# A change to a kernel

A Trainium2 kernel in raw Bass. Each change is traced through the code before it is run; then its result is given, and at the end why.

## The inputs

The reference program's inputs, by name, type and shape:

~~~text
x: float32 [625, 768]
src: int32 [10625]
dst: int32 [10625]
edge_type_3: int32 [10625]
edge_type_34: int32 [10625]
node_type_3: int32 [625]
L0_gnn_W_rel: float32 [34, 768, 768]
L0_gnn_W_root: float32 [768, 768]
L0_gnn_b_rgcn: float32 [768]
L0_gnn_W_gcn: float32 [768, 768]
L0_gnn_b_gcn: float32 [768]
L1_gnn_W1: float32 [768, 768]
L1_gnn_b1: float32 [768]
L1_gnn_W2: float32 [768, 768]
L1_gnn_b2: float32 [768]
L2_gnn_node_emb: float32 [3, 128]
L2_gnn_w_rel1: float32 [3, 896, 896]
L2_gnn_w_root1: float32 [896, 896]
L2_gnn_b1: float32 [896]
L2_gnn_w_rel2: float32 [3, 896, 768]
L2_gnn_w_root2: float32 [896, 768]
L2_gnn_b2: float32 [768]
L2_gnn_w_rel3: float32 [3, 768, 768]
L2_gnn_w_root3: float32 [768, 768]
L2_gnn_b3: float32 [768]
L3_gnn_W: float32 [768, 768]
L3_gnn_b: float32 [768]
~~~

## The kernel

This version passes the check below. Parts that the changes do not touch are left out, as marked.

~~~python
from collections import namedtuple
from contextlib import ExitStack
import concourse.bass as bass
from concourse import mybir
ALU = mybir.AluOpType
ACT = mybir.ActivationFunctionType
AX_X = mybir.AxisListType.X
F32 = mybir.dt.float32
F32R = mybir.dt.float32r
F16 = mybir.dt.float16
I32 = mybir.dt.int32
U16 = mybir.dt.uint16
N = 625
NT = 5
NP = N // NT
NPC = NP + 1
NC = NT * NPC
BANK = 512
PART = (NC // 4 * 2 + 2, NC - NC // 4 * 2 - 2)
LEFT = BANK - PART[0]
# ... lines 21 to 23 left out
EP = 125
EC = E // EP
SLOT = 128
LOT = 6
UNIT = 3
UNIT_COLS = UNIT * SLOT
# ... lines 30 to 49 left out
def row_statistics(v, stats, x, k):
    half = x.shape[2] // 2
# ... lines 52 to 54 left out
def row_scales(v, then, dve, inverted, rooted, count, moments, stats, var, rstd, tmp, tiles):
    at = slice(tiles[0], tiles[-1] + 1)
# ... lines 57 to 61 left out
    dve.wait_ge(rooted, count)
    newton_rsqrt(v, then, rstd[:, at], var[:, at], tmp[:, at])
def load_rows(nc, block, sem, source, h, parts, dinv, adj_all, a, ones_f, ones):
# ... lines 65 to 76 left out
    def _(sp):
        rows = source.rearrange("(k p) f -> p k f", p=NP)
        for f in range(fc):
            for part in (slice(0, 112), slice(112, NP)):
                sp.dma_start(chunk(h[part], f), chunk(rows[part], f)).then_inc(loaded[f], 16)
    @block.gpsimd
    def _(pool):
        nc.gpsimd.memset(ones_f[:], 1.0).then_inc(ones_ready, 1)
        pool.wait_ge(ones_ready, 1)
        nc.gpsimd.tensor_copy(ones[:], ones_f[:]).then_inc(ones_ready, 1)
# ... lines 87 to 95 left out
    def _(dve):
# ... lines 97 to 102 left out
        for f in range(fc):
# ... lines 104 to 106 left out
            v.tensor_tensor(chunk(h_lo, f), chunk(h, f), chunk(h_hi, f).bitcast(F32), ALU.subtract).then_inc(split, 1)
# ... lines 108 to 112 left out
def layer_buffers(nc, tag, ctx, width, out_width, mean, relations):
    fc = width // 128
    made = {}
    def sb(name, shape, dt):
        made[name] = ctx.enter_context(nc.sbuf_tensor(f"{tag}_{name}", shape, dt))
    if mean:
        sb("a_raw", [NP, NT, NC], U16)
        sb("ones", [NP, 2], F32R)
# ... lines 121 to 133 left out
    made["ps_g"] = ctx.enter_context(nc.psum_tensor(f"{tag}_ps_g", [128, 2, 2 * BANK], F32))
# ... lines 135 to 138 left out
def layer(nc, block, sem, buffers, index, before, tag, h, parts, a, width, out_width, bias, w_rel, relations,
# ... lines 140 to 143 left out
    half = out_width // 2
# ... lines 145 to 151 left out
    if mean:
        a_raw, ones, inv_rows = (buffers[name] for name in ("a_raw", "ones", "inv_rows"))
# ... lines 154 to 188 left out
    def _(sp):
# ... lines 190 to 203 left out
        if mean:
            with sp.Fori(0, relations) as r:
                sp.wait_ge(a_ready, r + 1)
                sp.dma_start(a_raw[:].rearrange("p k (a c) -> p (k a) c", a=2),
                             adj[bass.ds(r * NT, NT)].rearrange("k a p c -> p (k a) c")).then_inc(a_loaded, 16)
# ... lines 209 to 217 left out
    def _(act):
# ... lines 219 to 223 left out
        def chunk(s, f, to, source, uses, which, k):
            weights(s, f, uses)
            act.wait_ge(which, k)
            nc.scalar.copy(to, source).then_inc(g_hi_ready, 1)
# ... lines 228 to 265 left out
    def _(dve):
        v = nc.vector
        chain = [0]
        def then(ins):
            chain[0] += 1
            ins.then_inc(step, 1)
            dve.wait_ge(step, chain[0])
        def w_low(s, f):
            dve.wait_ge(w_hi_ready, s * fc + f + 1)
            v.tensor_tensor(w_lo[:, f, :], w_raw[:, f % ring, :], w_hi[:, f, :].bitcast(F32),
                            ALU.subtract).then_inc(w_ready, 1)
        def g_low(s, f, source, only=lambda cols: cols):
            dve.wait_ge(g_hi_ready, s * fc + f + 1)
            v.tensor_tensor(only(g_lo[:, f, :]), only(source), only(g_hi[:, f, :].bitcast(F32)),
                            ALU.subtract).then_inc(g_ready, 1)
        def take(s, first, last, relation=None):
            for d in range(NT):
                dve.wait_ge(o_summed, s * NT + d + 1)
                ps = ps_o[0:NP, d % 2, :, 0:half]
                to = (x if into_x else h)[:, d, 0:out_width].rearrange("p (a o) -> p a o", a=2)
# ... lines 286 to 290 left out
                v.scalar_tensor_tensor(to, ps, by, base, ALU.mult, ALU.add).then_inc(o_taken, 1)
# ... lines 292 to 294 left out
        def finish(d):
            rows = h[:, d, 0:out_width]
            if x is None:
                if relu:
# ... lines 299 to 301 left out
                    v.tensor_tensor(h_lo[:, d, 0:out_width], rows, h_hi[:, d, 0:out_width].bitcast(F32),
                                    ALU.subtract).then_inc(rows_split, 1)
# ... lines 304 to 331 left out
        def lower_parts(group):
            for d in group:
                dve.wait_ge(hi_ready, d + 1)
                v.scalar_tensor_tensor(h_lo[:, d, 0:out_width], h[:, d, 0:out_width], 0.0,
                                       h_hi[:, d, 0:out_width].bitcast(F32), ALU.max, ALU.subtract).then_inc(rows_split, 1)
# ... lines 337 to 376 left out
    def _(pe):
        t = nc.tensor
        def products(s):
            for d in range(NT):
# ... lines 381 to 384 left out
                for a_half in range(2):
                    cols = slice(a_half * half, (a_half + 1) * half)
                    for f in range(fc):
# ... lines 388 to 394 left out
                        mm = t.matmul(out, g_lo[:, f, rows], w_hi[:, f, cols], start=False, stop=(f == fc - 1))
                mm.then_inc(o_summed, 1)
        def wait_rows(k):
            pe.wait_ge(rows_split_before, k + 1)
        def over_edges(s):
            for f in range(fc):
# ... lines 401 to 407 left out
                for k in range(NT):
                    if not mean and f == 0 and index > 0:
                        wait_rows(k)
                    for part, rows in enumerate((h_hi, h_lo)):
                        for p in range(2):
                            at, cols = (LEFT, slice(0, PART[0])) if p == 0 else (BANK, slice(PART[0], NC))
                            mm = t.matmul(ps_g[:, buf, at:at + PART[p]], rows[:, k, f * 128:(f + 1) * 128],
                                          a[:, k, cols], start=(k == 0 and part == 0),
                                          stop=(k == NT - 1 and part == 1))
                mm.then_inc(g_summed, 1)
        if root:
            for f in range(fc):
                if f >= 2:
                    pe.wait_ge(g_ready, f - 1)
                for d in range(NT):
# ... lines 423 to 425 left out
                    mm = t.transpose(ps_g[:, f % 2, at:at + NP], h[:, d, f * 128:(f + 1) * 128], ident[0:NP, 0:NP])
                mm.then_inc(g_summed, 1)
            products(0)
        if mean:
            with pe.Fori(0, relations) as r:
                pe.wait_ge(a_ready, r + 2)
                if count_rows:
                    pe.wait_ge(g_ready, step_of(r) * fc)
                    for d in range(NT):
                        for k in range(NT):
                            mm = t.matmul(ps_g[0:NP, 1, 2 * d:2 * d + 2], a[:, k, column(d):column(d) + NP], ones[:],
                                          start=(k == 0), stop=(k == NT - 1))
                    mm.then_inc(rows_counted, 1)
# ... lines 439 to 451 left out
def prepare(nc, tag, types, units, src, dst, etype, x_dram, w_root, bias, w_first, x, h, ident, slot_dst, src_index,
            row_index, row_inv, plan, dinv, rows, sums, spare_rows, node_rows, list_rows, list_now,
# ... lines 454 to 456 left out
    half = width // 2
    tiles = UNIT * units
    chunk = 17
    group = tiles // 6
    per = BANK // EC
    rank_banks = -(-types // per)
    row_cols = 3 * UNIT
    per_row = BANK // row_cols
    part_units = units // 2
    lot_slots = UNIT * SLOT
    absent = 4 * SLOT - 1
# ... lines 468 to 470 left out
    with ExitStack() as ctx:
        def sb(name, shape, dt):
            return ctx.enter_context(nc.sbuf_tensor(f"{tag}_{name}", shape, dt))
        sem = semaphores(nc, tag, ctx)
        raw = sb("raw", [EP, 3, EC], I32)
        key = sb("key", [EP, EC], F16)
        loads = sb("loads", [EP, 2, EC], F16)
        loads_by = sb("loads_by", [EP, 2, EC, SLOT_RUN], F16)
        iota = sb("iota", [SLOT, tiles], F16)
        rank_iota = sb("rank_iota", [SLOT, SLOT], F16)
        ones = sb("ones", [SLOT, SLOT], F16)
        lower = sb("lower", [EP, EP], F16)
        upto = sb("upto", [types, types], F16)
        earlier = sb("earlier", [EC, EC], F16)
        diagonal = sb("diagonal", [types, types], F16)
        ident16 = sb("ident16", [SLOT, SLOT], F16)
        zeros = sb("zeros", [1, 1], F32)
        node_col = sb("node_col", [NP, NT], F32)
        spare = sb("spare", [SLOT, UNIT], F32)
        empty_rows = sb("empty_rows", [SLOT, 128], F32)
        early = sb("early", [SLOT, 6 * types * EC], F16)
        is_key = early[0:EP, 0:types * EC].rearrange("p (k c) -> p k c", c=EC)
        offsets = early[0:EC, types * EC:2 * types * EC].rearrange("p (k c) -> p k c", c=EC)
        diagonal_keys = early[0:types, 2 * types * EC:3 * types * EC].rearrange("p (k c) -> p k c", c=EC)
        bases = early[0:types, 3 * types * EC:4 * types * EC].rearrange("p (k c) -> p k c", c=EC)
        key_iota = early[0:EP, 4 * types * EC:5 * types * EC].rearrange("p (k c) -> p k c", c=EC)
        earlier_keys = early[0:EC, 5 * types * EC:6 * types * EC].rearrange("p (k c) -> p k c", c=EC)
        place = early[0:EP, 4 * types * EC:6 * types * EC].bitcast(F32)
        late = 2 * SLOT * part_units
        is_rank = early[0:NP, 0:late].rearrange("p (b s u) -> p b s u", b=2, u=part_units)
        rank_iotas = early[0:NP, late:late + SLOT * part_units].rearrange("p (s u) -> p s u", u=part_units)
        node_iota = early[:, 6 * types * EC - SLOT * group:6 * types * EC].rearrange("p (s t) -> p s t", t=group)
# ... lines 503 to 517 left out
        tile_flat = sb("is_tile", [SLOT, 2 * tiles * chunk], F16)
        at_slot = slot_flat[0:EP].rearrange("p (b i c s) -> p b i c s", b=2, i=2, c=chunk)
        is_tile = tile_flat[0:EP].rearrange("p (b c t) -> p b c t", b=2, c=chunk)
        node_tile_i = sb("node_tile_i", [SLOT, tiles], I32)
        node_tile = sb("node_tile", [SLOT, tiles], F16)
# ... lines 523 to 529 stand in the diff
        rank_i = sb("rank_i", [NP, NT, units], I32)
        rank_lo = sb("rank_lo", [NP, NT, units], F16)
        rank_hi = sb("rank_hi", [NP, NT, units], F16)
        third_iota = sb("third_iota", [NP, NT, UNIT, units], F16)
# ... lines 534 to 536 left out
        load = early[0:NP, 6 * types * EC - SLOT * group:6 * types * EC - SLOT * group + NT * 3 * tiles]\
# ... lines 538 to 557 left out
        bank = ctx.enter_context(nc.psum_tensor(f"{tag}_ps", [SLOT, 8, BANK], F32))
        sums_bank, small_bank = 6, 7
        ps_rank = bank[0:EP, 0:rank_banks, 0:per * EC]
        ps_tile = bank[0:EC, sums_bank, 0:2 * types].rearrange("p (k a) -> p k a", a=2)
        ps_total = bank[0:types, small_bank, 0:2]
        ps_end = bank[0:types, small_bank, 2:4]
        ps_lots = bank[0:2, small_bank, 4:6]
# ... lines 565 to 573 stand in the diff
        def ps_count_rows(k):
# ... lines 575 to 580 stand in the diff
        ends_loaded = sem("ends_loaded")
        x_loaded = [sem(f"x_loaded{k}") for k in range(NT)]
        root_loaded = sem("root_loaded")
        bias_stored = sem("bias_stored")
# ... lines 585 to 616 left out
        present_ready = sem("present_ready")
        count_ready = sem("count_ready")
# ... lines 619 to 644 left out
        def _(sp):
# ... lines 646 to 650 left out
            sp.dma_start(sums, bias.unsqueeze(0).broadcast_to([N, width])).then_inc(bias_stored, 16)
# ... lines 652 to 663 left out
        def _(pool):
            g = nc.gpsimd
            def count_up(to, pattern, base=0, channel=0):
                g.iota(to, pattern, base=base, channel_multiplier=channel,
                       allow_small_or_imprecise_dtypes=True).then_inc(consts_ready, 1)
            def keep(to, op, pattern, fill):
                g.affine_select(out=to, in_=to, compare_op=op, fill=fill, base=0, pattern=pattern, channel_multiplier=-1)\
                    .then_inc(consts_ready, 1)
            count_up(iota[:], [[1, tiles]])
            g.memset(ones[:], 1.0).then_inc(consts_ready, 1)
            g.memset(lower[:], 1.0).then_inc(consts_ready, 1)
            g.memset(earlier[:], 1.0).then_inc(consts_ready, 1)
            g.memset(diagonal[:], 0.0).then_inc(consts_ready, 1)
            g.memset(upto[:], 1.0).then_inc(consts_ready, 1)
            pool.wait_ge(consts_ready, 6)
            keep(lower[:], ALU.is_gt, [[1, EP]], 0.0)
            keep(earlier[:], ALU.is_gt, [[1, EC]], 0.0)
            keep(diagonal[:], ALU.not_equal, [[1, types]], 1.0)
            keep(upto[:], ALU.is_ge, [[1, types]], 0.0)
            g.memset(ident[:], 0.0).then_inc(consts_ready, 1)
            g.memset(empty_rows[:], 0.0).then_inc(consts_ready, 1)
            g.memset(zeros[:], 0.0).then_inc(consts_ready, 1)
            count_up(rank_iota[:], [[1, SLOT]], base=-absent)
# ... lines 687 to 690 left out
            keep(ident[:], ALU.not_equal, [[1, SLOT]], 1.0)
            pool.wait_ge(sources_ready, 1)
            pool.wait_ge(rows_stored, 32)
            for j in range(UNIT):
                g.indirect_dma_start(out=e_raw[:, j, :], out_offset=None, in_=rows,
                                     in_offset=bass.IndirectOffsetOnAxis(ap=src_index[:, j:j + 1], axis=0))\
                    .then_inc(first_gathered, 16)
            pool.wait_ge(bias_stored, 16)
            for d in range(NT - 1):
                pool.wait_ge(o_taken, 2 * d + 2)
                g.indirect_dma_start(out=sums, in_=h[:, d, 0:width], in_offset=None, compute_op=ALU.add,
                                     out_offset=bass.IndirectOffsetOnAxis(ap=node_rows[:, d:d + 1], axis=0))\
# ... lines 703 to 706 left out
        def _(act):
# ... lines 708 to 725 left out
            for f in range(fc):
                act.wait_ge(turned, f + 1)
                s.copy(root_g[:, f, 0:4 * NP], bank[:, 2 * (f % 2), 0:4 * NP])
                s.copy(root_g[:, f, 4 * NP:N], bank[:, 2 * (f % 2) + 1, 0:NP]).then_inc(root_g_ready, 1)
# ... lines 730 to 732 left out
            def take(n):
                act.wait_ge(o_summed, n + 1)
                s.copy(h[:, n // 2, n % 2 * half:(n % 2 + 1) * half], bank[0:NP, 4 + n % 2, 0:half]).then_inc(o_taken, 1)
# ... lines 736 to 750 left out
            s.copy(count_rows[:, 4 * NP:N], bank[0:units, 1, 0:NP]).then_inc(count_rows_ready, 1)
# ... lines 752 to 756 left out
        def _(dve):
            v = nc.vector
            chain = [0]
            def then(ins):
                chain[0] += 1
                ins.then_inc(step, 1)
                dve.wait_ge(step, chain[0])
# ... lines 764 to 790 left out
            v.tensor_scalar(bases, diagonal_keys, base[:, 0:1], float(lot_slots), ALU.mult, ALU.mult).then_inc(bases_ready, 1)
# ... lines 792 to 800 left out
            for b0, b1 in ((0, 3), (3, rank_banks - 1), (rank_banks - 1, rank_banks)):
                dve.wait_ge(ranked, b1)
                k0, k1 = b0 * per, min(types, b1 * per)
                cols = (k1 - k0) * EC // (b1 - b0)
# ... lines 805 to 808 left out
            v.engine_nop().then_inc(placed, 1)
# ... lines 810 to 824 left out
            def slots_of_chunk(n):
# ... lines 826 to 840 left out
                v.engine_nop().then_inc(chunk_ready, 1)
            dve.wait_ge(types_summed, 1)
            then(v.tensor_scalar(type_row[:], ps_type, float(types - 1), None, ALU.min))
            then(v.tensor_scalar(type_col[:], ps_type_col[:, 0:1], float(types - 1), None, ALU.min))
# ... lines 845 to 852 left out
            then(v.scalar_tensor_tensor(node_of[:], node_tile_i[:], -float(NP), ps_dst, ALU.mult, ALU.add))
            then(v.tensor_copy(node_tile[:], node_tile_i[:]))
            v.tensor_scalar(slot_dst[:, 0:tiles], ps_dst, 0.5, None, ALU.max)
            for k in range(NT):
                ins = v.tensor_scalar(in_tile[:, k, :], node_tile[:], float(k), None, ALU.is_equal)
            then(ins)
            dve.wait_ge(node_iota_ready, 1)
            for n in range(tiles // group):
                if n >= 2:
                    dve.wait_ge(nodes_used, n - 1)
                v.tensor_tensor(is_node[:, n % 2], node_iota,
# ... lines 864 to 876 stand in the diff
            dve.wait_ge(rank_iota_ready, 3)
            def is_rank_of(i):
                k, at = i // 2, slice(i % 2 * part_units, (i % 2 + 1) * part_units)
                if i >= 2:
# ... lines 881 to 889 left out
            then(v.tensor_scalar(third[:], ps_distinct, float(TWO), None, ALU.is_gt))
# ... lines 891 to 894 left out
            then(v.tensor_reduce(deg[:], count[:], AX_X, ALU.add))
# ... lines 896 to 898 left out
            then(v.tensor_scalar(whole_i[:], ps_whole, 1.0 / SLOT, -whole, ALU.mult, ALU.add))
            then(v.scalar_tensor_tensor(whole_lo[:], whole_i[:], -float(SLOT), ps_whole, ALU.mult, ALU.add))
            then(v.tensor_scalar(whole_hi[:], whole_i[:], float(SLOT), None, ALU.mult))
            v.tensor_tensor(load[:, :, 1], in_third, over_thirds(whole_hi), ALU.mult)
            then(v.tensor_tensor(load[:, :, 2], in_third, over_thirds(whole_lo), ALU.mult))
            v.engine_nop().then_inc(loads_ready, 1)
# ... lines 905 to 917 left out
            v.engine_nop().then_inc(list_ready, 1)
# ... lines 919 to 942 left out
        def _(pe):
            t = nc.tensor
            def keys_of(b):
                return slice(b * per, min(types, (b + 1) * per))
            def ranks(b):
                return bank[0:EP, b, 0:(keys_of(b).stop - keys_of(b).start) * EC]
            def turn(f):
# ... lines 950 to 953 left out
                for d in range(NT):
                    mm = t.transpose(ps_turned(f, d), h[:, d, f * 128:(f + 1) * 128], ident[0:NP, 0:NP])
                mm.then_inc(turned, 1)
            done = [0]
            def root(count):
                for i in range(done[0], done[0] + count):
                    n, f = i // fc, i % fc
                    cols = slice(n % 2 * half, (n % 2 + 1) * half)
                    out = bank[0:NP, 4 + n % 2, 0:half]
# ... lines 963 to 967 left out
                    mm = t.matmul(out, root_g[:, f, n // 2 * NP:(n // 2 + 1) * NP], root_w[:, f, cols],
                                  start=(f == 0), stop=(f == fc - 1))
                    if f == fc - 1:
                        mm.then_inc(o_summed, 1)
                done[0] += count
            def slots(n):
                pe.wait_ge(chunk_ready, n + 1)
                for c in range(chunk):
                    for i in range(2):
                        mm = t.matmul(ps_slot[:, i, 0:tiles], at_slot[:, n % 2, i, c, :], is_tile[:, n % 2, c, :],
                                      start=(n == 0 and c == 0 and i == 0),
                                      stop=(n == EC // chunk - 1 and c == chunk - 1), skip_group_check=True)
                mm.then_inc(chunk_used, 1)
            def counts(n):
                pe.wait_ge(nodes_ready, n + 1)
# ... lines 983 to 990 stand in the diff
                k = i // 2
                for n in range(part_units):
                    u = i % 2 * part_units + n
                    mm = t.matmul(ps_row(u), is_rank[:, i % 2, :, n], load[:, k, :, :, u],
                                  start=(k == 0 and u % per_row == 0), stop=(k == NT - 1 and u in (per_row - 1, units - 1)),
                                  skip_group_check=True)
                mm.then_inc(ranks_used, 1)
            pe.wait_ge(consts_ready, 2)
            for i in range(WARM):
                t.matmul(bank[:, small_bank, 0:4 * SLOT].rearrange("p (a s) -> p a s", a=4), ones[:],
                         ones[:].unsqueeze(1).broadcast_to([SLOT, 4, SLOT]), start=True, stop=True, skip_group_check=True)
            pe.wait_ge(consts_ready, 10)
            pe.wait_ge(keys_ready, 1)
            for k in range(types):
                mm = t.matmul(ps_tile[:, k, :], is_key[:, k, :], ones[0:EP, 0:2], start=True, stop=True, skip_group_check=True)
            mm.then_inc(tiles_summed, 1)
            pe.wait_ge(sums_copied, 1)
            t.matmul(ps_total, tile_sums[:, :, 0], ones[0:EC, 0:2], start=True, stop=True, skip_group_check=True)\
                .then_inc(totalled, 1)
            for b in range(rank_banks):
                t.matmul(ranks(b), lower[:], early[0:EP, keys_of(b).start * EC:keys_of(b).stop * EC],
                         start=True, stop=False, skip_group_check=True)
            pe.wait_ge(lots_ready, 1)
            t.matmul(ps_end, upto[:], lots[:], start=True, stop=True, skip_group_check=True)
            t.matmul(ps_lots, ones[0:types, 0:2], lots[:], start=True, stop=True, skip_group_check=True)\
                .then_inc(lots_summed, 1)
            pe.wait_ge(offsets_ready, 1)
            for b in range(rank_banks):
                t.matmul(ranks(b), ones[0:EC, 0:EP], offsets[:, keys_of(b), :].rearrange("p k c -> p (k c)"),
                         start=False, stop=False, skip_group_check=True)
            pe.wait_ge(bases_ready, 1)
            for b in range(rank_banks):
                t.matmul(ranks(b), ones[0:types, 0:EP], bases[:, keys_of(b), :].rearrange("p k c -> p (k c)"),
                         start=False, stop=True, skip_group_check=True).then_inc(ranked, 1)
            pe.wait_ge(behind_ready, 1)
            t.matmul(ps_type, ones[0:types, 0:units], behind[:], start=True, stop=True, skip_group_check=True)
            t.matmul(ps_type_col, behind[:], ones[0:types, 0:2], start=True, stop=True, skip_group_check=True)\
# ... lines 1028 to 1032 left out
            for n in range(EC // chunk):
                slots(n)
                root(4 if n < EC // chunk - 1 else 6)
            for n in range(tiles // group):
                counts(n)
# ... lines 1038 to 1051 stand in the diff
            pe.wait_ge(iotas_ready, 1)
            pe.wait_ge(root_g_ready, fc)
            for k in range(NT):
                mm = t.matmul(ps_count_rows(k), count[:, k, :], ident16[0:NP, 0:NP], start=True, stop=True,
                              skip_group_check=True)
            mm.then_inc(counts_turned, 1)
            root(5)
            pe.wait_ge(count_rows_ready, 1)
            for k in range(NT):
                mm = t.matmul(ps_whole[:, k, :], count_rows[:, k * NP:(k + 1) * NP], same_type[:], start=True, stop=True,
                              skip_group_check=True)
            mm.then_inc(whole_summed, 1)
# ... lines 1064 to 1072 left out
            t.matmul(ps_first, ones[:], first_list[:].rearrange("p t s -> p (t s)"), start=True, stop=True)\
                .then_inc(first_spread, 1)
            root(10 * fc - done[0])
HALF = NC // 2
# ... lines 1077 to 1081 left out
def add_means(nc, tag, units, w_rel, rows, sums, plan, src_index, slot_dst, row_index, row_inv, targets, node_rows, list_rows,
# ... lines 1083 to 1085 left out
    half = width // 2
# ... lines 1087 to 1094 left out
    with ExitStack() as ctx:
        def sb(name, shape, dt):
            return ctx.enter_context(nc.sbuf_tensor(f"{tag}_{name}", shape, dt))
# ... lines 1098 to 1100 left out
        pick = sb("pick", [SLOT, UNIT, UNIT_COLS], F32R)
# ... lines 1102 to 1108 left out
        bank = ctx.enter_context(nc.psum_tensor(f"{tag}_ps", [SLOT, 8, BANK], F32))
# ... lines 1110 to 1118 left out
        ones = sb("ones", [EP, EP], F16)
        lower = sb("lower", [EP, EP], F16)
# ... lines 1121 to 1125 left out
        rank = sb("rank", [EP, EC], F32)
# ... lines 1127 to 1151 left out
        before = sb("before", [EP, keys], F32)
# ... lines 1153 to 1197 left out
        def count(eng):
# ... lines 1199 to 1201 left out
        def unit(u):
            return nc.s_assert_within(u, 0, units - 2, skip_runtime_bounds_check_because="units - 1 bounds their number")
        def key_number(k):
            return nc.s_assert_within(k, 0, keys - 1, skip_runtime_bounds_check_because="two keys for each of key_units units")
# ... lines 1206 to 1219 left out
        def tile_number(a):
            return nc.s_assert_within(a, 0, 2 * NT - 1, skip_runtime_bounds_check_because="two halves for each of NT tiles")
        def has_third(eng, u):
            return eng.value_load(plan[0:1, 1, bass.ds(u, 1)], min_val=0, max_val=1)
        def if_third(eng, third, body):
            with eng.If(third):
# ... lines 1226 to 1231 stand in the diff
            per = per_bank(tiles)
            to = bank[:, 3 + i - 2, :] if is_spare(i) else ps_g[:, i % 2, :]
            return to[:, 0:per * tiles * SLOT].rearrange("p (c s) -> p c s", c=per)
        def is_spare(i):
# ... lines 1236 to 1239 left out
        def _(sp):
            def load(u, first):
                kind = sp.value_load(plan[0:1, 0, bass.ds(u, 1)], min_val=0, max_val=w_rel.shape[0] - 1)
                if first:
                    sp.sem_inc(list_loaded, 16)
                else:
                    sp.wait_ge(picked, u)
                    sp.dma_start(list_now[:], targets[bass.ds(u, 1), :].broadcast_to([SLOT, UNIT_COLS]))\
                        .then_inc(list_loaded, 16)
                for f in range(fc):
                    if first:
# ... lines 1251 to 1253 left out
                    sp.dma_start(w_raw[:, f, :], w_rel[bass.ds(kind, 1), f * 128:(f + 1) * 128, :].rearrange("a f o -> f (a o)"))\
# ... lines 1255 to 1269 left out
            with sp.Fori(1, count_passes(sp)) as n:
                p = pass_number(n)
                again_keys = keys_again(sp)
                with sp.Fori(0, kinds_again(sp)) as kind:
                    with sp.Fori(0, tiles_again(sp)) as m:
                        k = key_number(2 * NT * kind + m)
                        sp.wait_ge(key_copied, keys * p + k + 2)
                        sp.dma_start(halves[bass.ds(k, 1), :, :].rearrange("a p c -> p (a c)"),
                                     cnt[:, bass.ds(k, 1), :].rearrange("p a c -> p (a c)")).then_inc(adj_stored, 16)
# ... lines 1279 to 1281 left out
        def _(pool):
# ... lines 1283 to 1285 left out
            def gather(u, n):
                nc.gpsimd.tensor_copy(src_now[:], src_index[:, bass.ds(UNIT * u, UNIT)]).then_inc(index_ready, 1)
# ... lines 1288 to 1292 left out
            def scatter(u, n, third):
                nc.gpsimd.tensor_copy(row_now[:], row_index[:, bass.ds(UNIT * u, UNIT)]).then_inc(index_ready, 1)
# ... lines 1295 to 1321 left out
            nc.gpsimd.memset(ones[:], 1.0).then_inc(consts_ready, 1)
            nc.gpsimd.memset(lower[:], 1.0).then_inc(consts_ready, 1)
# ... lines 1324 to 1409 left out
        def _(dve):
            v = nc.vector
            chain = [0]
            def then(ins):
                chain[0] += 1
                ins.then_inc(step, 1)
                dve.wait_ge(step, chain[0])
# ... lines 1417 to 1434 left out
            def running_counts():
# ... lines 1436 to 1438 left out
                v.tensor_tensor(part_cnt[:, 1:keys], ends[:, 1:keys], ends[:, 0:keys - 1], ALU.subtract).then_inc(counted, 1)
# ... lines 1440 to 1477 left out
            def embeddings():
# ... lines 1479 to 1483 left out
                for t in range(emb_count):
                    for k in range(NT):
                        to = second.h[:, k, width:width + emb_dim]
# ... lines 1487 to 1513 left out
            def take_lists(p):
                dve.wait_ge(lists_summed, p + 1)
                v.tensor_scalar(slot_src2[:], ps_b[:, 0:tiles2], 1.0, None, ALU.subtract).then_inc(lists_taken, 1)
                v.tensor_scalar(slot_dst2[:], ps_b[:, tiles2:2 * tiles2], 1.0, None, ALU.subtract).then_inc(lists_taken, 1)
                dve.wait_ge(lists_taken, 2 * p + 2)
                dve.sem_inc(waited, 1)
            def key_onehots(k, b, before=0):
                dve.wait_ge(key_counted, k + before + 1)
                at = slot_src2[:, bass.ds(LOTS * k, LOTS)]
                v.tensor_tensor(is_src[:, b], node_iotas[:], at.unsqueeze(1).broadcast_to([SLOT, NP, LOTS]), ALU.is_equal)
                for j in range(LOTS):
                    ins = v.tensor_scalar(is_dst[:, b, j, :], node_iota[:], slot_dst2[:, bass.ds(LOTS * k + j, 1)], None,
                                          ALU.is_equal)
                ins.then_inc(onehots_ready, 1)
# ... lines 1528 to 1534 stand in the diff
                dve.wait_ge(e_hi_ready, UNIT * u + j + 1)
                v.tensor_tensor(e_lo[:, j, :], e_raw[:, j, :], e_hi[:, j, :].bitcast(F32), ALU.subtract)\
                    .then_inc(e_ready, 1)
            def split_w(u, f):
                dve.wait_ge(w_hi_ready, fc * u + f + 1)
                v.tensor_tensor(w_lo[:, f, :], w_raw[:, f, :], w_hi[:, f, :].bitcast(F32), ALU.subtract)\
                    .then_inc(w_ready, 1)
            def one_unit(u, beside=None, more=True):
                third = has_third(dve, u)
                def split_g(tiles):
                    per = per_bank(tiles)
                    for f in range(0, fc, per):
                        dve.wait_ge(g_hi_ready, fc * u + f + per)
                        at = slice(0, tiles * SLOT)
                        v.tensor_tensor(g_lo[:, f:f + per, at], sums_in_bank(f // per, tiles),
                                        g_hi[:, f:f + per, at].bitcast(F32), ALU.subtract).then_inc(g_ready, per)
# ... lines 1551 to 1562 left out
            v.engine_nop().then_inc(g_ready, 2)
# ... lines 1564 to 1593 left out
            with dve.Fori(1, count_passes(dve)) as n:
# ... lines 1595 to 1610 left out
                with dve.Fori(0, kinds_again(dve)) as kind:
                    with dve.Fori(0, tiles_again(dve)) as n:
# ... lines 1613 to 1615 left out
                        for whole, i in ((half_rows, tile_number(n)), (cnt, k)):
                            at = whole[:, bass.ds(i, 1), :].rearrange("p a c -> p (a c)")
# ... lines 1618 to 1622 left out
        def _(pe):
            t = nc.tensor
            def columns(n, before=0, where=first_rows):
                is_slot, is_tile = where
                pe.wait_ge(columns_ready, n + before + 1)
                for c in range(COLUMNS):
                    mm = t.matmul(ps_b[:, 0:2 * tiles2], is_slot[:, c, :], is_tile[:, c, :, :],
                                  start=False, stop=False, skip_group_check=True)
                mm.then_inc(columns_used, 1)
            def count_key(k, b, before=0):
                pe.wait_ge(key_copied, k + before + 1)
                pe.wait_ge(onehots_ready, k + before + 1)
                for j in range(LOTS):
                    mm = t.matmul(ps_b[0:NP, 0:HALF], is_src[:, b, :, j], is_dst[:, b, j, :],
                                  start=(j == 0), stop=(j == LOTS - 1), skip_group_check=True)
                mm.then_inc(key_counted, 1)
            def close_lists():
                t.matmul(ps_b[:, 0:2], zeros[:], zeros[:, 0:2], start=False, stop=True, skip_group_check=True)\
                    .then_inc(lists_summed, 1)
# ... lines 1642 to 1648 stand in the diff
                    for f in range(fc):
                        i = f // per
                        if f % per == 0 and is_spare(i):
                            pe.wait_ge(y_ready, 2 * u + 2)
# ... lines 1653 to 1662 stand in the diff
                    for f in range(fc):
                        if f >= fc - 2 and key_pair is not None:
                            count_key(key_number(2 * key_pair + f - (fc - 2)), f - (fc - 2))
                        pe.wait_ge(g_ready, fc * u + (max(f, 3) if tiles > 2 else f) + 3)
                        pe.wait_ge(w_ready, fc * u + f + 1)
                        for j in range(tiles):
                            at = slice(j * SLOT, (j + 1) * SLOT)
                            for g, w in ((g_hi, w_hi), (g_hi, w_lo), (g_lo, w_hi)):
                                for o0, o1 in (((0, 512), (512, width)) if j % 2 == 0 else ((0, 256), (256, width))):
                                    opens = (j * width + o0) % BANK == 0
                                    mm = t.matmul(ps_y[j][:, o0:o1], g[:, f, at], w[:, f, o0:o1],
                                                  start=(f == 0 and opens and g is g_hi and w is w_hi),
                                                  stop=(f == fc - 1 and g is g_lo), skip_group_check=True)
                        mm.then_inc(w_used, 1)
# ... lines 1677 to 1679 left out
            with pe.Fori(0, 2) as n:
                one_unit(unit(n))
            pe.wait_ge(consts_ready, 6)
            pe.wait_ge(counted, 1)
            t.matmul(ps_b[0:EP, 256:256 + keys], lower[:], part_cnt[:], start=True, stop=True, skip_group_check=True)
            t.matmul(ps_b[0:EP, 256 + keys:256 + 2 * keys], ones[:], part_cnt[:], start=False, stop=True,
                     skip_group_check=True).then_inc(summed, 1)
            with pe.Fori(2, LEAD) as n:
                one_unit(unit(n))
            with pe.Fori(0, list_units) as n:
                one_unit(unit(n + LEAD))
# ... lines 1691 to 1706 left out
def gnn_kernel(nc, d, out):
# ... lines 1708 to 1711 left out
    units = slots_of(types0, UNIT) // UNIT
# ... lines 1713 to 1716 left out
    with ExitStack() as ctx:
        x = ctx.enter_context(nc.sbuf_tensor("x_rows", [NP, NT, dim], F32))
        h = ctx.enter_context(nc.sbuf_tensor("h_rows", [NP, NT, wide], F32))
        ident = ctx.enter_context(nc.sbuf_tensor("ident", [128, 128], F32))
        adj_all = ctx.enter_context(nc.sbuf_tensor("adj_all", [NP, NT, NC], U16))
        dinv = ctx.enter_context(nc.sbuf_tensor("dinv", [NP, NT], F32))
        with ExitStack() as part:
            def sb(name, shape, dt):
                return part.enter_context(nc.sbuf_tensor(name, shape, dt))
            slot_dst = sb("s0_slot_dst", [SLOT, UNIT * units], F32)
# ... lines 1727 to 1732 left out
            list_now = sb("list_now", [SLOT, UNIT_COLS], F32)
# ... lines 1734 to 1748 left out
        before = (rows_split, None, 0)
# ... lines 1750 to 1785 left out
~~~

## The check

Each version is built for the chip and then run in the instruction-level simulator with its race detector on. The run must end, and the outputs must be finite and agree with the reference within bounds. A version can fail by a data race, a semaphore race, a deadlock, NaN or inf, wrong values, a read of memory that it has not written, or a refusal by the build. The simulator fills memory that was never written with NaN and refuses most reads of bytes that still belong to an earlier tile.

## Change 1, to the kernel above

~~~diff
--- before.py
+++ after.py
@@ -523,7 +523,10 @@
         node_of = sb("node_of", [SLOT, tiles], F16)
         in_tile = tile_flat[:, 0:NT * tiles].rearrange("p (k t) -> p k t", k=NT)
         is_node = slot_flat[:, 0:2 * SLOT * group].rearrange("p (b s t) -> p b s t", b=2, t=group)
-        present = sb("present", [NP, NT, units], F16)
+        in_lot = sb("in_lot", [NP, UNIT, NT, units], F16)
+        new_in_lot = sb("new_in_lot", [NP, UNIT, NT, units], F16)
+        present = sb("present", [NP, UNIT - 1, NT, units], F16)
+        lot_rank = sb("lot_rank", [NP, UNIT, NT, units], F32)
         count = sb("count", [NP, NT, units], F16)
         count_rows = sb("count_rows", [units, N], F16)
         rank = sb("rank", [NP, NT, units], F32)
@@ -565,9 +568,9 @@
         ps_type = bank[0:units, small_bank, 128:128 + units]
         ps_type_col = bank[0:units, small_bank, 8:10]
         ps_slot = bank[:, sums_bank, :].rearrange("p (i t) -> p i t", i=2)
-        ps_count = bank[:, sums_bank, 0:NT * units]
-        ps_node_rank = bank[0:NP, small_bank, 0:NT * units]
-        ps_distinct = bank[0:1, small_bank, NT * units:(NT + 1) * units]
+        ps_count = bank[:, 1:1 + UNIT, 0:NT * units]
+        per_rank_bank = BANK // units
+        ps_distinct = bank[0:1, small_bank, (UNIT * NT - per_rank_bank) * units:(UNIT * NT - per_rank_bank + 1) * units]
         ps_whole = bank[0:NP, sums_bank, 0:NT * units].rearrange("p (k u) -> p k u", k=NT)
         ps_list = bank[:, 0, 0:2 * SLOT].rearrange("p (a s) -> p a s", a=2)
         ps_first = bank[:, 1, 0:lot_slots]
@@ -575,6 +578,11 @@
             return bank[0:units, 4 * NP * (k // 4) // (4 * NP), (k % 4) * NP:(k % 4 + 1) * NP]
         def ps_turned(f, d):
             return bank[:, 2 * (f % 2) + d // 4, (d % 4) * NP:(d % 4 + 1) * NP]
+        def node_ranks(at):
+            b = at.start // per_rank_bank
+            first = at.start - b * per_rank_bank
+            return bank[:, sums_bank + b, first * units:(first + at.stop - at.start) * units]\
+                .rearrange("p (n u) -> p n u", u=units)
         def ps_row(u):
             return bank[:, 2 + u // per_row, u % per_row * row_cols:(u % per_row + 1) * row_cols]
         type_loaded = sem("type_loaded")
@@ -864,13 +872,26 @@
                                 node_of[:, n * group:(n + 1) * group].unsqueeze(1).broadcast_to([SLOT, SLOT, group]),
                                 ALU.is_equal).then_inc(nodes_ready, 1)
             dve.wait_ge(nodes_used, tiles // group)
-            by_tile = ps_count[0:NP].rearrange("p (u k) -> p k u", k=NT)
-            v.tensor_scalar(present[:], by_tile, 1.0, None, ALU.min).then_inc(present_ready, 1)
-            v.tensor_copy(count[:], by_tile).then_inc(count_ready, 1)
-            dve.wait_ge(present_ready, 1)
+            by_tile = ps_count[0:NP].rearrange("p j (u k) -> p j k u", k=NT)
+            then(v.tensor_scalar(in_lot[:].rearrange("p j k u -> p j (k u)"), by_tile, 1.0, None, ALU.min))
+            v.tensor_copy(new_in_lot[:, 0], in_lot[:, 0])
+            then(v.tensor_tensor(present[:, 0], in_lot[:, 0], in_lot[:, 1], ALU.max))
+            v.tensor_tensor(new_in_lot[:, 1], present[:, 0], in_lot[:, 0], ALU.subtract)
+            then(v.tensor_tensor(present[:, 1], present[:, 0], in_lot[:, 2], ALU.max))
+            then(v.tensor_tensor(new_in_lot[:, 2], present[:, 1], present[:, 0], ALU.subtract))
+            v.engine_nop().then_inc(present_ready, 1)
+            with nc.allow_low_precision(reason="counts up to the slots of a unit, exact in half precision"):
+                v.tensor_reduce(count[:], ps_count[0:NP].rearrange("p j (u k) -> p k u j", k=NT), AX_X, ALU.add)\
+                    .then_inc(count_ready, 1)
             dve.wait_ge(nodes_ranked, 1)
-            by_unit = ps_node_rank.rearrange("p (k u) -> p k u", k=NT)
-            then(v.scalar_tensor_tensor(rank[:], by_unit, -float(absent), present[:], ALU.add, ALU.mult))
+            for n in range(0, UNIT * NT, per_rank_bank):
+                at = slice(n, min(n + per_rank_bank, UNIT * NT))
+                ins = v.scalar_tensor_tensor(lot_rank[:].rearrange("p j k u -> p (j k) u")[:, at], node_ranks(at)[0:NP],
+                                             -float(absent), new_in_lot[:].rearrange("p j k u -> p (j k) u")[:, at],
+                                             ALU.add, ALU.mult)
+            then(ins)
+            then(v.tensor_tensor(rank[:], lot_rank[:, 0], lot_rank[:, 1], ALU.add))
+            then(v.tensor_tensor(rank[:], rank[:], lot_rank[:, 2], ALU.add))
             then(v.tensor_scalar(rank_i[:], rank[:], 1.0 / SLOT, float(absent) / SLOT - whole, ALU.mult, ALU.add))
             then(v.scalar_tensor_tensor(rank_lo[:], rank_i[:], -float(SLOT), rank[:], ALU.mult, ALU.add))
             then(v.tensor_copy(rank_hi[:], rank_i[:]))
@@ -983,8 +1004,8 @@
                 for i in range(group):
                     tile = n * group + i
                     u, j = tile // UNIT, tile % UNIT
-                    mm = t.matmul(ps_count[:, NT * u:NT * (u + 1)], is_node[:, n % 2, :, i], in_tile[:, :, tile],
-                                  start=(j == 0), stop=(j == UNIT - 1), skip_group_check=True)
+                    mm = t.matmul(ps_count[:, j, NT * u:NT * (u + 1)], is_node[:, n % 2, :, i], in_tile[:, :, tile],
+                                  start=True, stop=True, skip_group_check=True)
                 mm.then_inc(nodes_used, 1)
             def invert(i):
                 pe.wait_ge(ranks_ready, i + 1)
@@ -1038,14 +1059,19 @@
                 root(1 if n == 2 else 0)
             pe.wait_ge(present_ready, 1)
             pe.wait_ge(same_ready, 1)
-            t.matmul(ps_node_rank, lower[:], present[:].rearrange("p k u -> p (k u)"), start=True, stop=False,
-                     skip_group_check=True)
-            for k in range(NT - 1):
-                t.matmul(ps_node_rank[:, (k + 1) * units:NT * units].rearrange("p (a u) -> p a u", u=units), ones[0:NP, 0:NP],
-                         present[:, k:k + 1, :].broadcast_to([NP, NT - 1 - k, units]), start=False, stop=(k == NT - 2),
-                         skip_group_check=True)
+            by_lot = new_in_lot[:].rearrange("p j k u -> p (j k) u")
+            blocks = UNIT * NT
+            for n in range(0, blocks, per_rank_bank):
+                at = slice(n, min(n + per_rank_bank, blocks))
+                t.matmul(node_ranks(at)[0:NP], lower[:], by_lot[:, at], start=True, stop=False, skip_group_check=True)
+            for n in range(blocks - 1):
+                for b in range(0, blocks, per_rank_bank):
+                    at = slice(max(b, n + 1), min(b + per_rank_bank, blocks))
+                    if at.start < at.stop:
+                        t.matmul(node_ranks(at), ones[0:NP, :], by_lot[:, n:n + 1, :].broadcast_to([NP, at.stop - at.start, units]),
+                                 start=False, stop=(n == blocks - 2), skip_group_check=True)
             for k in range(NT):
-                mm = t.matmul(ps_distinct, ones[0:NP, 0:1], present[:, k, :], start=(k == 0), stop=(k == NT - 1),
+                mm = t.matmul(ps_distinct, ones[0:NP, 0:1], present[:, UNIT - 2, k, :], start=(k == 0), stop=(k == NT - 1),
                               skip_group_check=True)
             mm.then_inc(nodes_ranked, 1)
             pe.wait_ge(count_ready, 1)
@@ -1226,6 +1252,8 @@
                 body(3)
             with eng.Else():
                 body(2)
+        def reach(j, tiles):
+            return min(j + 1, tiles) * SLOT
         def per_bank(tiles):
             return BANK // (tiles * SLOT)
         def sums_in_bank(i, tiles):
@@ -1528,7 +1556,8 @@
             def make_pick(u):
                 dve.wait_ge(list_loaded, 16 * u + 16)
                 for j in range(UNIT):
-                    ins = v.tensor_scalar(pick[:, j, :], list_now[:], slot_dst[:, bass.ds(UNIT * u + j, 1)], None,
+                    at = slice(0, reach(j, UNIT))
+                    ins = v.tensor_scalar(pick[:, j, at], list_now[:, at], slot_dst[:, bass.ds(UNIT * u + j, 1)], None,
                                           ALU.is_equal)
                 ins.then_inc(picked, 1)
             def split_e(u, j):
@@ -1642,7 +1671,6 @@
             def one_unit(u, key_pair=None):
                 third = has_third(pe, u)
                 def sums_and_products(tiles):
-                    cols = tiles * SLOT
                     pe.wait_ge(picked, u + 1)
                     pe.wait_ge(e_ready, UNIT * u + UNIT)
                     per = per_bank(tiles)
@@ -1653,10 +1681,11 @@
                         elif f % per == 0:
                             pe.wait_ge(g_ready, fc * u + max(i - 3, 0) * per + 2)
                         sums = sums_in_bank(f // per, tiles)[:, f % per, :]
-                        for j in range(UNIT):
+                        for j in reversed(range(UNIT)):
+                            at = slice(0, reach(j, tiles))
                             for part, e in enumerate((e_hi, e_lo)):
-                                mm = t.matmul(sums, e[:, j, f * 128:(f + 1) * 128], pick[:, j, 0:cols],
-                                              start=(j == 0 and part == 0), stop=(j == UNIT - 1 and part == 1))
+                                mm = t.matmul(sums[:, at], e[:, j, f * 128:(f + 1) * 128], pick[:, j, at],
+                                              start=(j == UNIT - 1 and part == 0), stop=(j == 0 and part == 1))
                         if f % per == per - 1:
                             mm.then_inc(g_summed, per)
                     pe.wait_ge(y_ready, 2 * u + 2)
~~~

### Trace

1. Hunks in order.
   - Buffers: `present` becomes [NP, 2, NT, units]; `in_lot`, `new_in_lot` (F16) and `lot_rank` (F32) are new.
   - PSUM views: `ps_count` moves from bank 6 to banks 1 to 3; `ps_node_rank` (bank 7) goes; `node_ranks(at)` covers banks 6 and 7; `ps_distinct` moves within bank 7.
   - DVE: presence per lot, first lot per node, `count` by a reduce, rank by masked sums.
   - PE `counts`: one closed matmul per tile, into bank 1+j.
   - PE ranking: 15 blocks over two banks.
   - `add_means`: `reach`, a narrower `make_pick`, sums in reversed j with narrower columns.

2. Do the views fit? `units` comes from `slots_of`, which stands in left-out lines. `blocks` = 3·5 = 15. Two banks need `per_rank_bank = BANK // units` of at least 8, so units ≤ 64. At 64, bank 7 holds 7 blocks in columns 0 to 447 and `ps_distinct` takes 448 to 511. `ps_count` needs 5·units ≤ 512, which 64 meets. The printed lines show no larger value, so nothing follows against the views. SBUF growth at 64 is about 8 KiB per partition; the total cannot be formed.

3. Are banks 1 to 3 free when `counts(0)` starts? They held `ranks(b)` and the turned rows. ACT copies the turned rows out, ending in `root_g_ready`. The splits at 512 and 256 of `width` in `add_means`, with `opens` at j·width+o0 on a bank edge, fit width 768, so fc = 6. Before `counts`, `root(4 if n < EC // chunk - 1 else 6)` issues at least 6 products in a row, so at least one for each f, and each reads `root_g[:, f]`. Their wait stands in lines 963 to 967, left out, but the products cannot be right without it. The explicit `pe.wait_ge(root_g_ready, fc)` comes later. Nothing printed makes a fault here.

4. The counting itself. Tile = 3u+j writes `ps_count[:, j, 5u:5u+5]` with `start=True, stop=True`. Each output is written once, so a cleared written bit loses no sum: `first_mm` clears bits and not data, as the Trainium skill's PSUM page states. `wait_ge(nodes_used, tiles // group)` closes the read.

5. DVE chain. `in_lot` is waited through `then`. `new_in_lot[:, 0]` and `present[:, 0]` read it. `new_in_lot[:, 1]` and `present[:, 1]` read `present[:, 0]`, also after `then`. The last `then` precedes `engine_nop().then_inc(present_ready, 1)`. The output view "p j (k u)" has three dims against four of `by_tile`, with equal element count 15·units; the Trainium skill does not say how the builder compares them. `count` is an F16 reduce inside `allow_low_precision`, and at most 384 is exact in F16.

6. Is the rank right? Block order is (j k). `lower` gives the exclusive rank within a block, and each earlier block n adds its sum to blocks n+1 to 14. A node has one nonzero `new_in_lot`, so the three `lot_rank` slices sum to (rank − 511), or to 0 for an absent node, as the old formula gave. The last `present` slice, `UNIT - 2`, is the union over all lots, so `ps_distinct` counts the same nodes.

7. Partitions 125 to 127. The `lower` matmul writes 0:125, and the `ones[0:NP, :]` matmul writes 0:128 without start. On those three rows it may add to stale bytes, since bits act per 32-partition quadrant. The reader takes `node_ranks(at)[0:NP]`, and `ps_whole` also takes 0:NP, so those rows do not reach a printed result. `ps_distinct` with `start=(k == 0)` clears bits in bank 7 after the rank groups end; their data stays.

8. Who may overwrite banks 6 and 7 while DVE reads the ranks? DVE order is now: reduce with `count_ready`, then `dve.wait_ge(nodes_ranked, 1)`, then two `scalar_tensor_tensor` reads, n = 0 from bank 6 and n = 8 from bank 7 (at per_rank_bank 8). On PE, after `mm.then_inc(nodes_ranked, 1)`: `wait_ge(count_ready, 1)`, `wait_ge(iotas_ready, 1)`, `wait_ge(root_g_ready, fc)`, the count-row matmuls in banks 0 and 1, `root(5)` in bank 5, `wait_ge(count_rows_ready, 1)`, then `t.matmul(ps_whole[:, k, :], ...)`.
   `ps_whole` is `bank[0:NP, sums_bank, 0:NT * units]`: bank 6, columns 0 to 5·units − 1. The n = 0 read covers bank 6, columns 0 to 8·units − 1, on the same partitions. These are the same bytes.

9. Does one of those waits order the read before the write?
   - `count_ready` is incremented by the reduce, before DVE even waits on `nodes_ranked`; it was met before the bank 6 read.
   - `root_g_ready` comes from ACT copies of turned rows.
   - `count_rows_ready` comes from ACT's copy out of bank 1, after `counts_turned`, which follows only the PE's reading of `count`.
   - `root(5)` uses `o_summed` and `o_taken`, between PE and ACT.
   - `iotas_ready` is incremented in left-out lines; its place, before the matmuls that read `ident16`, points to a constant, not to the rank read.
   
   The first visible DVE signal after the rank read is for the `invert` stage (`ranks_ready`), which is not waited for before `ps_whole`.

10. Was it safe before? Bank 6 then held `ps_count`, whose last DVE read raised `count_ready`, so that wait guarded `ps_whole`. The ranks stood in bank 7, which `ps_whole` does not touch. The change moves the ranks under `ps_whole` and leaves the guard on the counts. Even where the PE takes longer in practice, no semaphore expresses the order. The skill's PSUM page requires guarding by bank and quadrant; TensorE writing while VectorE reads one bank and quadrant is a collision.

11. Other bank reuse. Banks 0 and 1 for `ps_count_rows` follow `count_ready`, after both reads of `ps_count`. `ps_row` in banks 2 and up is written behind `ranks_ready`. The first rank write in bank 6 follows `present_ready`, after DVE's `ps_dst` reads. These close.

12. `add_means`. Lots are ranked first-lot first, so lot j targets ranks below 128·(j+1), and the skipped `pick` columns would be zero. `make_pick` writes 128, 256 and 384 columns for j = 0, 1, 2; the matmul reads min(j+1, tiles)·128, never more. Reversed j opens with j = 2 over all tiles·128 columns with `start`, so j = 1 and j = 0 add to opened columns. Closed by `reach` being used on both sides.

13. Weighing. Steps 8 to 10 give an unordered PE write against a DVE read of bank 6, on the printed lines; only a hidden wait in left-out lines could order it. The operand shapes and SBUF space are lesser risks. The forecast is a data race between the `ps_whole` matmul and the first `lot_rank` read.

Verdict before the run: it fails with a data race (chance of passing: 22 in 100).

### Result

The version read memory that it had not written, or went out of bounds.

~~~text
RuntimeError: Attempt to read data for psum tensor prep_ps (id: 1) accessed memory that's partially uninitialized
~~~

## Trying a fix

The message reports a read in psum tensor `prep_ps` that includes unwritten bytes; it gives no address. Likely it is the accumulating read of `t.matmul(node_ranks(at), ones[0:NP, :], ...)`, set off by widening the output to 128 partitions. `lower` opens only rows 0 to 124, but the written bits span the quadrant, so rows 125 to 127 are added to old contents. In bank 6 `slots` wrote those rows only in columns 0:tiles and 256:256 + tiles, leaving gaps when tiles is below 256; ranks cross them. Restoring `0:NP` suffices, as all readers use those rows. Two further edits go along: `stop` at n = 13 never reaches bank 6, whose last addition precedes it, and `ps_whole` gets the rank-read guard of steps 8 to 10.

~~~diff
--- before.py
+++ after.py
@@ -891,4 +891,5 @@
                                              ALU.add, ALU.mult)
             then(ins)
+            v.engine_nop().then_inc(present_ready, 1)
             then(v.tensor_tensor(rank[:], lot_rank[:, 0], lot_rank[:, 1], ALU.add))
             then(v.tensor_tensor(rank[:], rank[:], lot_rank[:, 2], ALU.add))
@@ -1069,6 +1070,7 @@
                     at = slice(max(b, n + 1), min(b + per_rank_bank, blocks))
                     if at.start < at.stop:
-                        t.matmul(node_ranks(at), ones[0:NP, :], by_lot[:, n:n + 1, :].broadcast_to([NP, at.stop - at.start, units]),
-                                 start=False, stop=(n == blocks - 2), skip_group_check=True)
+                        t.matmul(node_ranks(at)[0:NP], ones[0:NP, 0:NP],
+                                 by_lot[:, n:n + 1, :].broadcast_to([NP, at.stop - at.start, units]),
+                                 start=False, stop=(n == at.stop - 2), skip_group_check=True)
             for k in range(NT):
                 mm = t.matmul(ps_distinct, ones[0:NP, 0:1], present[:, UNIT - 2, k, :], start=(k == 0), stop=(k == NT - 1),
@@ -1084,4 +1086,5 @@
             root(5)
             pe.wait_ge(count_rows_ready, 1)
+            pe.wait_ge(present_ready, 2)
             for k in range(NT):
                 mm = t.matmul(ps_whole[:, k, :], count_rows[:, k * NP:(k + 1) * NP], same_type[:], start=True, stop=True,
~~~

Every accumulated rank row is now opened by `lower` first, and each bank's last addition now carries `stop`. The second `present_ready` increment follows the completed rank reads; it depends only on `nodes_ranked`, already raised, so the new PE wait closes no cycle. It is also ordered after the first increment and the PE wait that counted it. Remaining risks are a different unwritten read in left-out lines, or a further bank reuse. These weigh less than the direct match in bank 6. Chance of passing: 84 in 100.

The patched version passed the check.

The run bears out that the patch clears the unwritten read; the patched version was not run on a chip. It cures the fault by removing the extra rows and keeps the whole change. The `stop` and `present_ready` hunks were never tested apart from the row limit, so no run proves either needed. The message gives no address: that the unwritten bytes lay in bank 6 rests on the size of `tiles` and on PE lines that are left out. The new wait gives up any overlap of the `ps_whole` matmuls with the rank reads.

## Why change 1 failed

The Trainium skill's PSUM page decides the case: any matmul write sets the written bit for the whole 32-partition quadrant and column, so a later matmul without `first_mm` adds onto whatever the rows outside the opening output hold. That add reads PSUM.

The old code paired `lower[:]` with `ones[0:NP, 0:NP]`, so the opening and continuing matmuls had the same 125 rows.

A chip would add stale bytes too, but in rows that the printed code does not read. For this fault only the checker objects.

The trace in hindsight. Step 7 had the place: "On those three rows it may add to stale bytes". It then closed on "those rows do not reach a printed result", assuming that only a later DVE read counts. The accumulating matmul is itself a read, and the check fails on unwritten memory whether or not the result is used. Comparing `[0:NP]` on the opening matmul with the bare `node_ranks(at)` on the next, then listing what had written bank 6 on those rows, would have shown it.

Step 13 consequently ranked the wrong fault first. The race of steps 8 to 10 is not settled: the message does not report it, and no run isolates it. In the failing version the printed lines show no wait that orders `ps_whole` in bank 6 after the rank read. The patched version supplies one with `pe.wait_ge(present_ready, 2)`, but passed with that wait and the row limit together.

To carry over. When a PSUM accumulation group gains or changes matmuls, compare the output partitions of the opening matmul with those of each `start=False` matmul. Extra rows within a written quadrant are read by the add on every column whose written bit is set, even if nothing reads them afterwards. In a quadrant that the opening matmul does not write, the bits left by earlier matmuls decide whether the later one adds or overwrites.
